# A change to a kernel

A Trainium2 kernel in Tile for eight cores. Each change is traced through the code before it is run; then its result is given, and at the end why.

## The inputs

From the reference program:

~~~python
kernel_name = 'mk_adj_resnorm_d2_adj_r2_2e3fe5'
~~~

The reference program's inputs, by name, type and shape, before any split over the cores:

~~~text
x: bfloat16 [5120, 64]
adj: bfloat16 [5120, 5120]
L0_gnn_W_u: bfloat16 [64, 64]
L0_gnn_diag_u: bfloat16 [2048]
L0_gnn_par_u: bfloat16 [2]
L0_gnn_W_i: bfloat16 [64, 64]
L0_gnn_diag_i: bfloat16 [3072]
L0_gnn_par_i: bfloat16 [2]
L0_gnn_ln_gamma: bfloat16 [64]
L0_gnn_ln_beta: bfloat16 [64]
L1_gnn_weights: bfloat16 [4, 64, 64]
L1_gnn_bias: bfloat16 [64]
~~~

## The kernel

This version passes the check below.

~~~python
import concourse.bass as bass
from concourse import mybir
from concourse.masks import make_identity
BF = mybir.dt.bfloat16
F32 = mybir.dt.float32
ALU = mybir.AluOpType
AX = mybir.AxisListType
ACTF = mybir.ActivationFunctionType
GROUPS = [list(range(8))]
EPS = 1e-5
def input_shard_spec():
    ax = ("core_a", "core_b", "hbm")
    return {"adj": (None, ax), "x": (ax, None)}
class Chains:
    def __init__(self, fill=None):
        self.tasks = []
        self.fill = fill
    def add(self, eng, ns, fn, *deps, prio=0):
        ns = ns if isinstance(ns, tuple) else (ns,)
        engs = (eng,) if len(ns) == 1 else tuple(eng)
        self.tasks.append((dict(zip(engs, ns)), fn, deps, prio))
        return len(self.tasks) - 1
    def emit(self):
        free, done, ran, left = {}, {}, {}, list(range(len(self.tasks)))
        def hop(d, eng):
            if ran[d] == eng:
                return {"P": 0, "A": 34}.get(eng, 127)
            return 200 if ran[d] == "P" else 140
        while left:
            cand = []
            for i in left:
                engs, fn, deps, _ = self.tasks[i]
                if all(d in done for d in deps):
                    cand.append(min(
                        (max([free.get(e, 0)] + [done[d] + hop(d, e) for d in deps]) + ns, ns, i, e)
                        for e, ns in engs.items()))
            cand = [(end - ns, i, e, ns) for end, ns, i, e in cand]
            t0, i0, e0, _ = min(cand)
            near = 60 if e0 == "P" else 10
            _, i, t, eng, ns = min((self.tasks[i][3], i, t, e, ns)
                                   for t, i, e, ns in cand if t <= t0 + near and e == e0)
            left.remove(i)
            engs, fn, _, _ = self.tasks[i]
            if eng == "P" and self.fill and free.get("P", 0) and t - free["P"] > 150:
                self.fill(int((t - free["P"] - 100) / 40))
            done[i] = free[eng] = t + ns
            ran[i] = eng
            if len(engs) > 1:
                fn(eng)
            else:
                fn()
def kernel(tc, ins, outs):
    nc = tc.nc
    adj, x, out = ins["adj"], ins["x"], outs[0]
    ENG = {getattr(mybir.EngineType, e) for e in ("PE", "DVE", "Activation", "Pool", "SP")}
    def rows_view(ap2d, m):
        return ap2d.rearrange("(r m p) c -> m p r c", p=128, m=5)[m]
    with tc.sbuf_pool(name="sb", bufs=1) as sb, tc.psum_pool(name="ps", bufs=1) as ps, tc.manual_schedule(engines=ENG):
        V, S, T, G = nc.vector, nc.scalar, nc.tensor, nc.gpsimd
        w2 = sb.tile([64, 2, 64], BF, name="w2")
        Ai = [sb.tile([128, 8, 384], BF, name=f"Ai{m}") for m in range(5)]
        Au = [sb.tile([128, 8, 256], BF, name=f"Au{m}") for m in range(5)]
        xo = sb.tile([128, 5, 64], BF, name="xo")
        dg = sb.tile([40, 128], BF, name="dg")
        par = sb.tile([128, 2, 2], BF, name="par")
        def piece(buf, view, m, lo, hi):
            nc.sync.dma_start(out=buf[m][:, lo:hi, :], in_=rows_view(view, m)[:, lo:hi, :])
        pid = V.partition_id()
        eps = sb.tile([128, 1], F32, name="eps")
        V.memset(eps[:], EPS)
        warm = sb.tile([128, 1], F32, name="warm")
        S.activation(out=warm[:], in_=eps[:], func=ACTF.Abs_reciprocal_sqrt)
        G.dma_start(out=w2[:, 0, :], in_=ins["L0_gnn_W_u"][:, :])
        G.dma_start(out=w2[:, 1, :], in_=ins["L0_gnn_W_i"][:, :])
        G.dma_start(out=dg[16:40, :], in_=ins["L0_gnn_diag_i"][:].rearrange("(g p) -> g p", p=128))
        S.dma_start(out=par[:, 0, :], in_=ins["L0_gnn_par_u"][:].partition_broadcast(128))
        S.dma_start(out=par[:, 1, :], in_=ins["L0_gnn_par_i"][:].partition_broadcast(128))
        adj_u, adj_i = adj[:, 0:256], adj[:, 256:640]
        nc.sync.dma_start(out=xo[:].rearrange("p j f -> p (j f)"), in_=x[:, :].rearrange("(p j) f -> p (j f)", j=5))
        piece(Au, adj_u, 0, 0, 4)
        nc.sync.dma_start(out=dg[0:16, :], in_=ins["L0_gnn_diag_u"][:].rearrange("(g p) -> g p", p=128))
        piece(Au, adj_u, 0, 4, 8)
        piece(Au, adj_u, 1, 0, 8)
        piece(Au, adj_u, 2, 0, 8)
        piece(Au, adj_u, 3, 0, 4)
        def items_of(pid):
            return [nc.s_assert_within(v, 0, 1, skip_runtime_bounds_check_because="0 or 1 for every pid in 0..7")
                    for v in (pid >> 2, ((pid + 1) >> 2) - ((pid + 1) >> 3))]
        item = [bass.ds(i, 1) for i in items_of(pid)]
        idb = sb.tile([128, 128], BF, name="idb")
        make_identity(nc, idb[:])
        sel = sb.tile([40, 5], BF, name="sel")
        V.tensor_copy(out=sel[:], in_=idb[0:40, bass.ds(pid * 5, 5)])
        gam = sb.tile([128, 64], BF, name="gam")
        bet = sb.tile([128, 64], BF, name="bet")
        bia = sb.tile([128, 1, 64], BF, name="bia")
        wl = sb.tile([64, 2, 64], BF, name="wl")
        wl2 = sb.tile([128, 2, 64], BF, name="wl2")
        cc1 = sb.tile([128, 2], F32, name="cc1")
        V.memset(cc1[0:64, 0:1], 1.0)
        V.memset(cc1[64:128, 0:1], 2.0)
        V.memset(cc1[0:64, 1:2], 0.0)
        V.memset(cc1[64:128, 1:2], 4.0)
        x1p = sb.tile([128, 5, 128], BF, name="x1p")
        G.memset(x1p[64:128], 0.0)
        def center(E, out_ap, in_ap, n, name, lo=0, hi=128):
            c = sb.tile([128, n], F32, name=f"cs_{name}")[lo:hi, :]
            V.tensor_reduce(out=c, in_=in_ap, op=ALU.add, axis=AX.X)
            E.tensor_scalar_mul(out=c, in0=c, scalar1=-1.0 / 64)
            for j in range(n):
                E.tensor_scalar_add(out=out_ap[:, j, :], in0=in_ap[:, j, :], scalar1=c[:, j:j + 1])
        w2c = sb.tile([64, 2, 2, 64], BF, name="w2c")
        V.tensor_scalar_add(out=w2c[:, :, 1, :], scalar1=-1.0 / 64,
                            in0=idb[0:64, 0:64].rearrange("p (o f) -> p o f", o=1).to_broadcast([64, 2, 64]))
        ws = sb.tile([64, 2], F32, name="ws")
        V.tensor_reduce(out=ws[:], in_=w2[:], op=ALU.add, axis=AX.X)
        V.tensor_scalar_mul(out=ws[:], in0=ws[:], scalar1=-1.0 / 64)
        for j, i in enumerate(item):
            V.tensor_scalar_add(out=w2c[:, j, 0, :], in0=w2[:, i, :].rearrange("p j f -> p (j f)"), scalar1=ws[:, i])
        def dummies(n):
            w = ps.tile([128, 64], F32, name="wrm", tag="tac")
            for _ in range(n):
                T.matmul(w[:], lhsT=idb[:], rhs=idb[:, 0:64], start=True, stop=True)
        ATi = [sb.tile([128, 3, 8, 128], BF, name=f"ATi{m}") for m in range(5)]
        ATu = [sb.tile([128, 2, 8, 128], BF, name=f"ATu{m}") for m in range(5)]
        e_own = [sb.tile([128, n, 64], BF, name=f"e_own{n}") for n in (2, 3)]
        e_all = [sb.tile([128, 8, n, 64], BF, name=f"e_all{n}") for n in (2, 3)]
        ki, ku = [2, 3, 4], [0, 1]
        pairs = (("tp0", "tp1"), ("acc3", "acc4"), ("acc0", "acc1"))
        def Acol(m, d, k):
            return Au[m][:, d, 128 * k:128 * k + 128] if k < 2 else Ai[m][:, d, 128 * (k - 2):128 * (k - 1)]
        def transposes(m, ks, AT, k0, tags, evacs, ds=range(8)):
            n, nd, H = len(ks), len(ds), len(tags)
            R = 128 // H
            pl = [ps.tile([128, n, nd, R], BF, name="pth", tag=t) for t in tags]
            for i, k in enumerate(ks):
                for j, d in enumerate(ds):
                    a = Acol(m, d, k)
                    for h in range(H):
                        s = slice(R * h, R * h + R)
                        T.transpose(pl[h][:, i, j, :], a[s, :], idb[s, s])
            for h in range(H):
                dst = AT[m][:, ks[0] - k0:ks[0] - k0 + n, ds[0]:ds[0] + nd, R * h:R * h + R]
                src = pl[h][:]
                if nd == 8:
                    dst, src = dst.rearrange("p k d c -> p (k d) c"), src.rearrange("p k d c -> p (k d) c")
                if evacs[h] == "v":
                    V.tensor_copy(out=dst, in_=src)
                else:
                    S.copy(out=dst, in_=src)
        def S1(t, m, ks, k0, ds=range(8)):
            for d in ds:
                for k in ks:
                    T.matmul(t[:, k - k0, :], lhsT=Acol(m, d, k), rhs=e_all[m >= 2][:, d, m - 2 * (m >= 2), :],
                             start=(m == 0 and d == 0 and k == ks[0]), stop=(m == 4 and d == 7),
                             skip_group_check=True)
        def AT(k, m, d):
            return ATu[m][:, k, d, :] if k < 2 else ATi[m][:, k - 2, d, :]
        def unit(acc, m, k, b, first, last):
            for d in range(8):
                T.matmul(acc[m][:, d, :], lhsT=AT(k, m, d), rhs=b(k), start=(first and d == 0),
                         stop=last, skip_group_check=True)
        cls = ((0, slice(0, 2)), (1, slice(2, 5)))
        xT = sb.tile([64, 128, 5], BF, name="xT")
        pxt = ps.tile([64, 5, 128], BF, name="pxt", tag="acc3")
        psd = ps.tile([128, 5], F32, name="psd", tag="acc4")
        pe_ = [ps.tile([128, n, 2, 64], F32, name="pe_", tag=t) for n, t in ((2, "acc2"), (3, "acc1"))]
        xc = sb.tile([128, 5, 64], F32, name="xc")
        sc = sb.tile([128, 2], F32, name="sc")
        sd = sb.tile([128, 5], F32, name="sd")
        for j in range(5):
            T.transpose(pxt[:, j, :], xo[:, j, :], idb[:])
        T.matmul(psd[:], lhsT=dg[:], rhs=sel[:], start=True, stop=True)
        S.copy(out=xT[:].rearrange("f p j -> f j p"), in_=pxt[:])
        V.tensor_mul(out=sc[:], in0=par[:, :, 0], in1=par[:, :, 1])
        for j, ms in enumerate((slice(0, 1), slice(1, 5))):
            V.tensor_scalar_mul(out=sd[:, ms], in0=psd[:, ms], scalar1=sc[:, item[j]])
        xTr = xT[:].rearrange("f p j -> f (p j)")
        for j, ms in cls:
            for m in range(ms.start, ms.stop):
                T.matmul(pe_[j][:, m - ms.start, :, :], lhsT=xTr[:, 128 * m:128 * m + 128],
                         rhs=w2c[:, int(m > 0), :, :], start=(m == ms.start), stop=True, skip_group_check=True)
            S.copy(out=xc[:, ms, :], in_=pe_[j][:, :, 1, :])
            for i in range(ms.stop - ms.start):
                m = ms.start + i
                V.scalar_tensor_tensor(out=e_own[j][:, i, :], in0=pe_[j][:, i, 0, :], scalar=sd[:, m:m + 1],
                                       in1=xc[:, m, :], op0=ALU.mult, op1=ALU.add)
            if j == 0:
                V.tensor_copy(out=Au[3][0:1, 4, 0:2], in_=e_own[0][0:1, 1, 0:2])
        def T_users(m):
            transposes(m, ku, ATu, 0, pairs[m % 3], "va")
        T_users(0)
        dummies(12)
        with tc.collective(replica_groups=GROUPS, shared_outs=[e[:] for e in e_all], sems=2) as cc:
            for j in range(2):
                cc.remote_dma_broadcast_einops(e_all[j][:], e_own[j][:], remote_sem=cc.sems[j],
                                               repeat="R p m f -> S p R m f")
            for j in range(2):
                cc.wait_inc(cc.sems[j], 16, acquire=[e_all[j][:]])
        piece(Au, adj_u, 3, 4, 8)
        for m in range(4, 5):
            piece(Au, adj_u, m, 0, 8)
        for m in range(4):
            for h in ((0, 8),) if m < 2 else ((0, 4), (4, 8)):
                piece(Ai, adj_i, m, *h)
        for d in range(0, 8, 2):
            piece(Ai, adj_i, 4, d, d + 2)
        bt = sb.tile([128, 5, 64], BF, name="bt")
        b2 = lambda k: bt[:, k, :]
        tau = ps.tile([128, 2, 64], F32, name="tau", tag="tac")
        T_users(1)
        T_users(2)
        S1(tau, 0, ku, 0)
        S1(tau, 1, ku, 0)
        S1(tau, 2, ku, 0)
        T_users(3)
        S1(tau, 3, ku, 0)
        S1(tau, 4, ku, 0)
        V.tensor_copy(out=bt[:, 0:2, :], in_=tau[:])
        T_users(4)
        xb = sb.tile([128, 5, 64], F32, name="xb")
        betc = sb.tile([128, 1, 64], F32, name="betc")
        wst = [sb.tile([n, 1, 64], F32, name=f"wst{i}") for i, n in enumerate((64, 128, 128))]
        wc0 = sb.tile([128, 1, 64], BF, name="wc0")
        wc1 = sb.tile([128, 1, 64], BF, name="wc1")
        bic = sb.tile([128, 1, 64], BF, name="bic")
        wq = sb.tile([128, 1, 64], BF, name="wq")
        def const_bias():
            center(V, bic[:], bia[:], 1, "bia")
        def const_b0():
            V.memset(wc0[64:128], 0.0)
            V.tensor_sub(out=wst[0][:, 0, :], in0=wl[:, 0, :], in1=wl[:, 1, :])
            V.tensor_add(out=wst[0][:, 0, :], in0=wst[0][:, 0, :], in1=idb[0:64, 0:64])
            center(V, wc0[0:64], wst[0][:], 1, "w0", 0, 64)
        def const_b1():
            lo = slice(0, 64)
            V.tensor_scalar_mul(out=wst[1][:, 0, :], in0=wl2[:, 0, :], scalar1=cc1[:, 0:1])
            V.scalar_tensor_tensor(out=wst[1][lo, 0, :], in0=wl2[lo, 1, :], scalar=-3.0, in1=wst[1][lo, 0, :],
                                   op0=ALU.mult, op1=ALU.add)
            center(V, wc1[:], wst[1][:], 1, "w1")
        def const_b3():
            V.tensor_scalar_mul(out=wst[2][:, 0, :], in0=wl2[:, 1, :], scalar1=cc1[:, 1:2])
            center(V, wq[:], wst[2][:], 1, "wq")
        acc, tac = [], None
        def users_units(m):
            acc.append(ps.tile([128, 8, 64], F32, name=f"acc{m}", tag=f"acc{m}"))
            for k in ku:
                unit(acc, m, k, b2, first=(k == 0), last=False)
        def T_items(m, h, pair):
            transposes(m, ki, ATi, 2, pairs[pair], "va", range(4 * h, 4 * h + 4))
        for m in range(3):
            users_units(m)
        for m in range(4):
            T_items(m, 0, 0)
            T_items(m, 1, 1)
            if tac is None:
                tac = ps.tile([128, 3, 64], F32, name="tac", tag="tac")
            S1(tac, m, ki, 2)
            if m == 0:
                V.memset(gam[0:1, 0:2], 0.0)
                G.dma_start(out=gam[:], in_=ins["L0_gnn_ln_gamma"][:].partition_broadcast(128))
                G.dma_start(out=bet[:], in_=ins["L0_gnn_ln_beta"][:].partition_broadcast(128))
                G.dma_start(out=bia[:, 0, :], in_=ins["L1_gnn_bias"][:].partition_broadcast(128))
                w4 = ins["L1_gnn_weights"]
                G.dma_start(out=wl[:], in_=w4[0:3:2, :, :].rearrange("a i o -> i a o"))
                G.dma_start(out=wl2[0:64, :, :], in_=w4[1:4:2, :, :].rearrange("a i o -> i a o"))
                G.dma_start(out=wl2[64:128, :, :], in_=w4[2:4, :, :].rearrange("a i o -> i a o"))
        for d in range(0, 8, 2):
            S1(tac, 4, ki, 2, range(d, d + 2))
            if d == 2:
                T_items(4, 0, 0)
        V.tensor_copy(out=bt[:, 2:5, :], in_=tac[:])
        T_items(4, 1, 1)
        center(V, betc[:], bet[:].rearrange("p (o f) -> p o f", o=1), 1, "bet")
        for j in range(5):
            V.scalar_tensor_tensor(out=xb[:, j, :], in0=xc[:, j, :], scalar=2.0, in1=betc[:, 0, :],
                                   op0=ALU.mult, op1=ALU.add)
        const_b3()
        X = sb.tile([128, 5, 3, 64], BF, name="X")
        Q = sb.tile([128, 5, 64], BF, name="Q")
        rv = {s: [sb.tile([128, 8, 64], BF, name=f"rv{s}_{m}") for m in range(5)] for s in (2, 3, 4, 5)}
        og = [sb.tile([32, 8, 4, 64], BF, name=f"og{m}") for m in range(5)]
        stat = sb.tile([128, 8, 5], F32, name="stat")
        junk = sb.tile([128, 5, 64], BF, name="junk")
        gh = sb.tile([128, 5, 64], F32, name="gh")
        junk2 = sb.tile([128, 5, 64], F32, name="junk2")
        y2 = sb.tile([128, 5, 64], F32, name="y2")
        zzT = sb.tile([128, 5, 128], BF, name="zzT")
        oo = [sb.tile([128, 64], BF, name=f"oo{m}") for m in range(5)]
        SS, RS, RR, GS, SS2, RS2, RR2, NB = range(8)
        def st(m, i, n=1):
            return stat[:, i, m:m + n]
        ch = Chains()
        bank = dict(enumerate(acc))
        shared = [r[:] for q in rv.values() for r in q] + [o[:] for o in og]
        with tc.collective(replica_groups=GROUPS, shared_outs=shared, sems=25) as cc:
            def sem(s, m):
                return cc.sems[5 * (s - 2) + m]
            def send(s, m, after, both=False):
                P = sb.tile([128, 8, 64], BF, name=f"P{s}_{m}")
                def push():
                    cc.remote_dma_broadcast_einops(rv[s][m][:], P[:], remote_sem=sem(s, m),
                                                   rearrange="R p S f -> S p R f")
                engs = ("AV", (478, 598)) if both else ("A", (478, ))
                if not isinstance(after, dict):
                    pieces = [(P[:], m, after)]
                else:
                    engs = ("AV", (270, 300))
                    pieces = [(P[:, 4 * h:4 * h + 4, :], (m, h), after[h]) for h in range(2)]
                e = [ch.add(*engs, lambda eng="A", o=o, i=i: copy_on(eng, o, bank[i][:]), *a, prio=-1)
                     for o, i, a in pieces]
                g = ch.add("G", 100, push, *e)
                n = ch.add(f"N{s}{m}", 680, lambda: cc.wait_inc(sem(s, m), 16, acquire=[rv[s][m][:]]), g)
                return e, n
            def copy_on(eng, out_ap, in_ap):
                if eng == "A":
                    S.copy(out=out_ap, in_=in_ap)
                else:
                    V.tensor_copy(out=out_ap, in_=in_ap)
            def new_bank(m, shape, name):
                bank[m] = ps.tile(shape, F32, name=name, tag=f"acc{m}")
            def h_unit(m, k):
                if k == 0:
                    new_bank(m, [128, 8, 64], f"acc{m}")
                unit(bank, m, k, b2, first=(k == 0), last=(k == 4))
            def h_units(m):
                after = [ch.add("P", 264, lambda m=m, k=k: h_unit(m, k)) for k in ((ku + ki) if m > 2 else ki)]
                evacd[m], arrive[m] = send(2, m, after)
            def fold_pe(m):
                new_bank(m, [128, 64], f"hps{m}")
                for r in range(8):
                    T.matmul(bank[m][:], lhsT=idb[:], rhs=rv[2][m][:, r, :], start=(r == 0), stop=(r == 7))
            arrive, evacd, hfold = {}, {}, {}
            def h_fold(m):
                hfold[m] = ch.add("P", 264, lambda m=m: fold_pe(m), arrive[m], *evacd[m], prio=-1)
            for m in range(3):
                h_units(m)
            for m in range(3):
                h_fold(m)
            for m in (3, 4):
                h_units(m)
                h_fold(m)
            x1, bank_free = {}, {"tac": ()}
            for m in range(5):
                f = hfold[m]
                g = ch.add("V", 143, lambda m=m: V.tensor_tensor_reduce(
                    out=gh[:, m, :], in0=bank[m][:], in1=gam[:], scale=-1.0 / 64, scalar=0.0, op0=ALU.mult, op1=ALU.add,
                    accum_out=st(m, GS)), f)
                a = ch.add("A", 200, lambda m=m: S.activation(out=junk[:, m, :], in_=bank[m][:], func=ACTF.Square,
                                                              accum_out=st(m, SS)), f, g)
                bank_free[m] = (a, g)
                g = ch.add("V", 163, lambda m=m: V.tensor_scalar(
                    out=gh[:, m, :], in0=gh[:, m, :], scalar1=-64.0, scalar2=st(m, GS), op0=ALU.mult, op1=ALU.add), g)
                a = ch.add("A", 190, lambda m=m: S.activation(out=st(m, RR), in_=st(m, SS), func=ACTF.Abs_reciprocal_sqrt,
                                                              bias=eps[:], scale=1.0 / 64), a)
                y = ch.add("V", 196, lambda m=m: V.scalar_tensor_tensor(
                    out=y2[:, m, :], in0=gh[:, m, :], scalar=st(m, RR), in1=xb[:, m, :],
                    op0=ALU.mult, op1=ALU.add), a, g)
                a = ch.add("V", 143, lambda m=m: V.tensor_tensor_reduce(
                    out=junk2[:, m, :], in0=y2[:, m, :], in1=y2[:, m, :], scale=1.0, scalar=0.0, op0=ALU.mult,
                    op1=ALU.add, accum_out=st(m, SS2)), y)
                a = ch.add("A", 190, lambda m=m: S.activation(out=st(m, RR2), in_=st(m, SS2), func=ACTF.Abs_reciprocal_sqrt,
                                                              bias=eps[:], scale=1.0 / 64), a)
                x1[m] = ch.add("V", 135, lambda m=m: V.tensor_mul(
                    out=X[:, m, 0, :], in0=y2[:, m, :], in1=st(m, RR2).to_broadcast([128, 64])), a)
            def step(s, b, ready, mo, early, groups, split):
                order = [(m, k) for k, c in enumerate(early) for m in mo[:c]]
                i = 0
                for g in groups:
                    order += [(m, k) for k in range(5) for m in mo[i:i + g] if (m, k) not in order]
                    i += g
                tail = [(m, k) for m, k in order if m == split][len(early):] if groups[-1] == 1 and split == mo[-1] else []
                seq = []
                for m, k in order:
                    if m != split:
                        seq.append((m, k, None))
                    elif (m, k) not in tail:
                        seq += [(m, k, 0), (m, k, 1)]
                seq += [(m, k, h) for h in range(2) for m, k in tail]
                n, out, units = {}, {}, {}
                def go(m, k, h):
                    i = m if h is None else (m, h)
                    n[i] = n.get(i, 0) + 1
                    if n[i] == 1:
                        if h is None:
                            new_bank(m, [128, 8, 64], f"acc{s}_{m}")
                        else:
                            bank[i] = ps.tile([128, 4, 64], F32, name=f"acc{s}_{m}{h}", tag=f"acc{m}" if h else "tac")
                    for d in range(8) if h is None else range(4 * h, 4 * h + 4):
                        T.matmul(bank[i][:, d if h is None else d % 4, :], lhsT=AT(k, m, d), rhs=b(k),
                                 start=(n[i] == 1 and d in (0, 4 * (h or 0))), stop=(n[i] == 5), skip_group_check=True)
                for m, k, h in seq:
                    u = units.setdefault(m, {}).setdefault(h, [])
                    u.append(ch.add("P", 264 if h is None else 132, lambda m=m, k=k, h=h: go(m, k, h), ready[k],
                                    *bank_free["tac" if h == 0 else m]))
                    if sum(map(len, units[m].values())) == (5 if h is None else 10):
                        e, out[m] = send(s, m, u if h is None else units[m], s != 4)
                        if h is None:
                            bank_free[m] = e
                        else:
                            bank_free["tac"], bank_free[m] = e[:1], e
                return out
            def fold(out_ap, r):
                with nc.allow_low_precision(reason="fp32 fold, rounded once to the bf16 matmul operand"):
                    V.tensor_reduce(out=out_ap, in_=r[:].rearrange("p r f -> p f r"), op=ALU.add, axis=AX.X)
            def folds(s, arrived, dst):
                return {m: ch.add("V", 602, lambda m=m: fold(dst(m), rv[s][m]), arrived[m]) for m in arrived}
            M5 = MO = list(range(5))
            arrived = step(3, lambda k: X[:, k, 0, :], x1, M5, [5, 5], [2, 1, 1, 1], 0)
            z1 = folds(3, arrived, lambda m: X[:, m, 1, :])
            free = {}
            def x1T():
                free["px"] = ps.tile([64, 5, 128], BF, name="px", tag="tp0")
                for m in range(5):
                    T.transpose(free["px"][:, m, :], X[:, m, 0, :], idb[:])
            x1_T = ch.add("P", 330, x1T, *x1.values())
            x1_T = ch.add("AV", (584, 400), lambda e: copy_on(e, x1p[0:64], free["px"][:]), x1_T, z1[4])
            w0 = ch.add("V", 1100, const_b0, x1[4])
            wb = ch.add("V", 550, const_bias, w0, z1[4])
            arrived = step(4, lambda k: X[:, k, 1, :], z1, M5, [5, 3], [1] * 5, 0)
            z2 = folds(4, arrived, lambda m: X[:, m, 2, :])
            w1 = ch.add("V", 1150, const_b1, z1[4])
            free["tp0"] = (x1_T,)
            q, zz = {}, {}
            for m in M5:
                tag = ("tp1", "tp0")[m % 2]
                pz = {}
                def z_T(m=m, tag=tag, pz=pz):
                    ch.fill = None
                    pz[0] = ps.tile([128, 128], F32, name=f"pz{m}", tag=tag)
                    T.matmul(pz[0][:], lhsT=X[:, m, 1:3, :].rearrange("p a f -> p (a f)"), rhs=idb[:],
                             start=True, stop=True)
                def z_q(m=m, tag=tag, pz=pz):
                    pz[1] = ps.tile([128, 64], F32, name=f"pq{m}", tag=tag)
                    T.matmul(pz[1][:], lhsT=zzT[:, m, :], rhs=wq[:, 0, :], start=True, stop=True)
                a = ch.add("P", 66, z_T, z2[m], *free.get(tag, ()), prio=-1)
                zz[m] = ch.add("AV", (160, 200), lambda e, m=m, pz=pz: copy_on(e, zzT[:, m, :], pz[0][:]), a)
                a = ch.add("P", 33, z_q, zz[m], prio=-1)
                q[m] = ch.add("AV", (160, 135), lambda e, m=m, pz=pz: copy_on(e, Q[:, m, :], pz[1][:]), a)
                free[tag] = (q[m],)
            arrived = step(5, lambda k: Q[:, k, :], q, MO, [5, 5], [2, 1, 1, 1], 4)
            def y_head(out_ap, m, first, last, skip):
                T.matmul(out_ap, lhsT=idb[:], rhs=bic[:, 0, :], start=first, stop=False, skip_group_check=skip)
                T.matmul(out_ap, lhsT=zzT[:, m, :], rhs=wc1[:, 0, :], start=False, stop=False, skip_group_check=skip)
                T.matmul(out_ap, lhsT=x1p[:, m, :], rhs=wc0[:, 0, :], start=False, stop=last, skip_group_check=skip)
            def y_bank(m):
                new_bank(m, [128, 64], f"yps{m}")
                y_head(bank[m][:], m, True, False, False)
            def y_fold(m):
                for r in range(8):
                    T.matmul(bank[m][:], lhsT=idb[:], rhs=rv[5][m][:, r, :], start=False, stop=(r == 7))
            def normalize(m, src, dep, n=1):
                a = ch.add("A", 190, lambda: S.activation(out=st(m, RR, n), in_=st(m, SS, n), func=ACTF.Abs_reciprocal_sqrt,
                                                          bias=eps[:], scale=1.0 / 64), *dep)
                def fin(e, c):
                    if e == "A":
                        S.activation(out=oo[c][:], in_=src(c), func=ACTF.Copy, scale=st(c, RR))
                    else:
                        V.tensor_mul(out=oo[c][:], in0=src(c), in1=st(c, RR).to_broadcast([128, 64]))
                    cc.remote_dma_broadcast_einops(
                        og[c][:], oo[c][:].rearrange_multi_partition("(q a) f -> q a f", a=4), remote_sem=sem(6, c),
                        repeat="R q a f -> S q R a f")
                for c in range(m, m + n):
                    ch.add("AV", (230, 140), lambda e, c=c: fin(e, c), a)
            for m in MO:
                h = ch.add("P", 99, lambda m=m: y_bank(m), x1_T, zz[m], wb, w1, *bank_free[m])
                a = ch.add("P", 264, lambda m=m: y_fold(m), arrived[m], h)
                a = ch.add("A", 200, lambda m=m: S.activation(
                    out=junk[:, m, :], in_=bank[m][:], func=ACTF.Square, accum_out=st(m, SS)), a)
                normalize(m, lambda m: bank[m][:], [a])
            ch.emit()
            for m in MO:
                cc.wait_inc(sem(6, m), 16, acquire=[og[m][:]])
        for m, e in zip(MO, (nc.sync, nc.scalar, nc.sync, nc.scalar, nc.sync)):
            rows = out[:, :].rearrange("(r t q a) c -> t q r (a c)", r=8, t=5, a=4)[m]
            e.dma_start(out=rows, in_=og[m][:].rearrange("q r a f -> q r (a f)"))
~~~

## The check

Each version is built for the chip and then run in the instruction-level simulator with its race detector on. The run must end, and the outputs must be finite and agree with the reference within bounds. A version can fail by a data race, a semaphore race, a deadlock, NaN or inf, wrong values, a read of memory that it has not written, or a refusal by the build. The simulator fills memory that was never written with NaN and refuses most reads of bytes that still belong to an earlier tile. Tile gives a tile its slot at its first write; tiles of one tag take their slots in the order in which the code first writes them, while other ready work may be reordered; a deadlock over slots is found when the kernel is built.

## Change 1, to the kernel above

~~~diff
--- before.py
+++ after.py
@@ -340,6 +340,7 @@
             for m in (3, 4):
                 h_units(m)
                 h_fold(m)
+            last = {}
             x1, bank_free = {}, {"tac": ()}
             for m in range(5):
                 f = hfold[m]
@@ -394,6 +395,7 @@
                     u.append(ch.add("P", 264 if h is None else 132, lambda m=m, k=k, h=h: go(m, k, h), ready[k],
                                     *bank_free["tac" if h == 0 else m]))
                     if sum(map(len, units[m].values())) == (5 if h is None else 10):
+                        last[s] = u[-1:]
                         e, out[m] = send(s, m, u if h is None else units[m], s != 4)
                         if h is None:
                             bank_free[m] = e
@@ -409,33 +411,40 @@
             arrived = step(3, lambda k: X[:, k, 0, :], x1, M5, [5, 5], [2, 1, 1, 1], 0)
             z1 = folds(3, arrived, lambda m: X[:, m, 1, :])
             free = {}
-            def x1T():
-                free["px"] = ps.tile([64, 5, 128], BF, name="px", tag="tp0")
-                for m in range(5):
-                    T.transpose(free["px"][:, m, :], X[:, m, 0, :], idb[:])
-            x1_T = ch.add("P", 330, x1T, *x1.values())
-            x1_T = ch.add("AV", (584, 400), lambda e: copy_on(e, x1p[0:64], free["px"][:]), x1_T, z1[4])
             w0 = ch.add("V", 1100, const_b0, x1[4])
             wb = ch.add("V", 550, const_bias, w0, z1[4])
             arrived = step(4, lambda k: X[:, k, 1, :], z1, M5, [5, 3], [1] * 5, 0)
             z2 = folds(4, arrived, lambda m: X[:, m, 2, :])
             w1 = ch.add("V", 1150, const_b1, z1[4])
-            free["tp0"] = (x1_T,)
+            def x1T(m):
+                if m == 0:
+                    free["px"] = ps.tile([64, 4, 128], F32, name="px", tag="tac")
+                T.matmul(free["px"][:, m, :], lhsT=X[:, m, 0, :], rhs=idb[:], start=(m == 0), stop=True,
+                         skip_group_check=True)
+            x1_T = [ch.add("P", 66, lambda m=m: x1T(m), *last[4], *bank_free["tac"]) for m in range(4)]
+            x1_T = ch.add("AV", (478, 598), lambda e: copy_on(e, x1p[0:64, 0:4, :], free["px"][:]), *x1_T, prio=1)
+            bank_free["tac"] = (x1_T,)
             q, zz = {}, {}
             for m in M5:
                 tag = ("tp1", "tp0")[m % 2]
                 pz = {}
                 def z_T(m=m, tag=tag, pz=pz):
                     ch.fill = None
-                    pz[0] = ps.tile([128, 128], F32, name=f"pz{m}", tag=tag)
-                    T.matmul(pz[0][:], lhsT=X[:, m, 1:3, :].rearrange("p a f -> p (a f)"), rhs=idb[:],
-                             start=True, stop=True)
+                    pz[0] = ps.tile([128, 2, 128], F32, name=f"pz{m}", tag=tag)
+                    T.matmul(pz[0][:, 0, :], lhsT=X[:, m, 1:3, :].rearrange("p a f -> p (a f)"), rhs=idb[:],
+                             start=True, stop=True, skip_group_check=True)
+                    if m == 4:
+                        T.matmul(pz[0][0:64, 1, :], lhsT=X[:, m, 0, :], rhs=idb[:], start=False, stop=True,
+                                 skip_group_check=True)
                 def z_q(m=m, tag=tag, pz=pz):
                     pz[1] = ps.tile([128, 64], F32, name=f"pq{m}", tag=tag)
                     T.matmul(pz[1][:], lhsT=zzT[:, m, :], rhs=wq[:, 0, :], start=True, stop=True)
                 a = ch.add("P", 66, z_T, z2[m], *free.get(tag, ()), prio=-1)
-                zz[m] = ch.add("AV", (160, 200), lambda e, m=m, pz=pz: copy_on(e, zzT[:, m, :], pz[0][:]), a)
-                a = ch.add("P", 33, z_q, zz[m], prio=-1)
+                zz[m] = ch.add("AV", (160, 200), lambda e, m=m, pz=pz: copy_on(e, zzT[:, m, :], pz[0][:, 0, :]), a)
+                if m == 4:
+                    x1_4 = ch.add("AV", (160, 200), lambda e, pz=pz: copy_on(e, x1p[0:64, 4, :], pz[0][0:64, 1, :]), a,
+                                  prio=1)
+                a = ch.add("P", 33, z_q, zz[m], *([x1_4] if m == 4 else []), prio=-1)
                 q[m] = ch.add("AV", (160, 135), lambda e, m=m, pz=pz: copy_on(e, Q[:, m, :], pz[1][:]), a)
                 free[tag] = (q[m],)
             arrived = step(5, lambda k: Q[:, k, :], q, MO, [5, 5], [2, 1, 1, 1], 4)
@@ -463,7 +472,7 @@
                 for c in range(m, m + n):
                     ch.add("AV", (230, 140), lambda e, c=c: fin(e, c), a)
             for m in MO:
-                h = ch.add("P", 99, lambda m=m: y_bank(m), x1_T, zz[m], wb, w1, *bank_free[m])
+                h = ch.add("P", 99, lambda m=m: y_bank(m), x1_T, x1_4, zz[m], wb, w1, *bank_free[m])
                 a = ch.add("P", 264, lambda m=m: y_fold(m), arrived[m], h)
                 a = ch.add("A", 200, lambda m=m: S.activation(
                     out=junk[:, m, :], in_=bank[m][:], func=ACTF.Square, accum_out=st(m, SS)), a)
~~~

### Trace

1. The diff, hunk by hunk.
 - `last = {}`: a Python dict filled while tasks are declared.
 - `last[s] = u[-1:]` in `step`: records the newest unit task of the destination that has just completed.
 - The old `x1T` (bf16 transposes, tag `tp0`) is gone. The new one makes four matmuls into `px`, `[64, 4, 128]` F32, tag `tac`, followed by a copy into `x1p[0:64, 0:4, :]`. `bank_free["tac"]` becomes `(x1_T,)`, and `free["tp0"]` is no longer seeded.
 - `z_T`: `pz` becomes `[128, 2, 128]` F32. For m=4 a second matmul goes to `[0:64, 1, :]`, and the new copy `x1_4` fills `x1p[0:64, 4, :]`. `z_q` for m=4 waits on `x1_4`.
 - `y_bank` gains the dependency `x1_4`.

2. Sizes and banks. `px` is 4·128·4 = 2048 bytes per partition, exactly one bank. `pz` is 2·128·4 = 1024 bytes. The PSUM tags remain `tac`, `tp0`, `tp1` and `acc0` to `acc4` (`acc2` included), eight banks in all. No tile outgrows its bank, and SBUF gains nothing.

3. Operands of `x1T`. `lhsT=X[:, m, 0, :]` is `[128, 64]` and `rhs=idb[:]` is `[128, 128]`, so the output is `[64, 128]`, matching `free["px"][:, m, :]`. Both inputs are bf16 and the output is F32 in PSUM. Multiplying by the identity and rounding back to bf16 reproduces the bf16 values. The copy has `[64, 4, 128]` on both sides. ScalarE and VectorE may both read PSUM and write SBUF.

4. Does the missing `start` on m=1..3 add onto old data? m=0 has start=True. The Trainium skill's PSUM page says this clears the written bits of the whole 2 KiB bank over the quadrants written, here partitions 0..63. Columns 128..511 therefore have clear bits, and m=1, 2, 3 each overwrite their own 128 columns. That holds only if m=0 is issued first. The four tasks share identical dependencies, `*last[4], *bank_free["tac"]`, and identical priority and cost, so their start times are equal at every selection. `min((prio, i, ...))` takes the lowest index, so m=0 goes first. A `prio=-1` task may come between them, but it writes another bank. The tile is also created in the m=0 call, so `free["px"]` exists for the others.

5. What is `last[4]`? Step 4 has early `[5, 3]`, groups `[1]*5`, split 0. The order is k=0 for m=0..4, k=1 for m=0..2, then the remaining k of m=0, m=1 and so on to m=4. `tail` is empty because split 0 differs from `mo[-1]`=4. The condition fires for m=0 at ten half units, then at five units each for m=1..4. The last assignment is m=4, k=4. That task depends on `z1[4]`, which depends on step 3's m=4 arrival and so on all five `x1` tasks. Every `X[:, m, 0, :]` is written, in emission order, before `x1T` reads it.

6. Is the `tac` slot free for `px`? Step 4's split tile `acc4_00` sits on `tac`. `send` returns two copy tasks, and `bank_free["tac"]` is `e[:1]`, the copy of half 0. That copy needs all five half-0 units, so `px` follows both the writes and the read of `acc4_00`. The next `tac` tile is `acc5_40` in step 5, split 4. Its half-0 units take `*bank_free["tac"]`, now `(x1_T,)`. At that time `x1_T` is the copy task, since the name was rebound before the assignment. The slot order is `acc4_00`, `px`, `acc5_40`, with each reader emitted before the next writer.

7. Can `prio=1` on the copy strand step 5? The emitter ranks only tasks whose dependencies are done and always removes one, so a low priority delays the task and cannot block it. `x1_T` depends only on the four matmuls, and nothing there leads back to step 5. Each engine queue follows one topological order, so no cycle arises.

8. The dropped `free["tp0"]`. `tp0` was last used by `T_items(4, 0, 0)`, whose copies are written in the program before `ch.emit()`. The first `pz` on `tp0` is m=1 with `free.get(tag, ())` empty, and nothing remains to be read from an earlier tile. m=3 then waits for `q[1]`.

9. `z_T` for m=4. The index 4%2=0 gives `tp1`. The first matmul has start=True and writes columns 0..127 of all four quadrants, clearing the bank's bits first. The second has start=False and writes columns 128..255 on partitions 0..63. Its bits are clear, so it overwrites. Both run back to back in one task. The output `[64, 128]` fits `pz[0][0:64, 1, :]`. For m=0..3, slice 1 is never written, but `zz` reads only `[:, 0, :]`, so no NaN is taken in.

10. Could `pq4` take the slot while `x1_4` still reads `pz4`? Both are on `tp1`. `z_q` for m=4 has `*([x1_4] if m == 4 else [])` beside `zz[m]`, so both readers are emitted first. The lambda binds `pz=pz`, m=4's own dict, and `pz[0]` is not replaced by `pz[1]`.

11. `zz[4]` and `x1_4` may land on A and V with no edge between them in the task list, both reading one bank. The PSUM page counts two reads by two engines on one bank and quadrant as a collision. Here both read the same tile, and Tile serializes any same-bank pair of two engines within a tensor, so the second carries a wait. This closes.

12. Readers of `x1p`. `y_head` reads `x1p[:, m, :]` over 128 partitions. Rows 64..127 come from `G.memset(x1p[64:128], 0.0)`, rows 0..63 of m=0..3 from `x1_T`, and rows 0..63 of m=4 from `x1_4`. `y_bank` lists both. `x1_4` is bound in the m=4 trip, before the `for m in MO` loop uses it. The two copies write disjoint columns.

13. Removed and moved lines: `w0`, `wb` and `w1` keep their dependencies, and `y_bank` still lists `wb` and `w1`. Remote sends, `sem(s, m)` numbers and `rv` buffers are untouched. The parameter `last` in `unit` and `y_head` is local and does not disturb the dict.

14. Weighing: no fault is left. The riskiest new access is the pair of reads of `pz4` around its slot's reuse by `pq4`. It is closed by the `x1_4` dependency of `z_q` and by same-bank serialization. The start-less matmuls rest on the index tie-break of step 4, which holds. The forecast is a pass.

Verdict before the run: it passes the check (chance of passing: 91 in 100).

### Result

The version passed the check.

## Why change 1 passed

A near version read memory that it had not written, or went out of bounds:

~~~text
concourse.bass_interp.WorkerFailure: Worker process crashed during simulation: 1 (exit code 1), 2 (exit code 1), 4 (exit code 1), 6 (exit code 1), 7 (exit code 1), 8 (exit code 1)
Worker 1 raised RuntimeError: Attempt to read data for psum tensor pz4_1867 (id: 75) accessed memory that's potentially conflicting with
- pq2_1815 (line 440, id: 69)
(The other workers' errors are in this exception's `raised`, and on stderr.)
~~~

From that version to this one:

~~~diff
--- before.py
+++ after.py
@@ -432,9 +432,9 @@
                     ch.fill = None
                     pz[0] = ps.tile([128, 2, 128], F32, name=f"pz{m}", tag=tag)
+                    T.matmul(pz[0][:, 0, :], lhsT=X[:, m, 1:3, :].rearrange("p a f -> p (a f)"), rhs=idb[:],
+                             start=True, stop=True, skip_group_check=True)
                     if m == 4:
-                        T.matmul(pz[0][0:64, 1, :], lhsT=X[:, m, 0, :], rhs=idb[:], start=True, stop=True,
+                        T.matmul(pz[0][0:64, 1, :], lhsT=X[:, m, 0, :], rhs=idb[:], start=False, stop=True,
                                  skip_group_check=True)
-                    T.matmul(pz[0][:, 0, :], lhsT=X[:, m, 1:3, :].rearrange("p a f -> p (a f)"), rhs=idb[:],
-                             start=(m < 4), stop=True, skip_group_check=True)
                 def z_q(m=m, tag=tag, pz=pz):
                     pz[1] = ps.tile([128, 64], F32, name=f"pq{m}", tag=tag)
~~~

The easiest place to break is `z_T` for m=4, where two matmuls of different heights share one bank. The rule is on the Trainium skill's PSUM page: a first matmul clears the written bits of the whole 2 KiB bank, but only over the 32-partition quadrants that its output touches. A later matmul without the flag adds where a bit is set and overwrites where it is clear.

In this version the matmul into `pz[0][:, 0, :]` comes first with `start=True`. It covers all four quadrants, so the following `start=False` write to `pz[0][0:64, 1, :]` finds clear bits in columns 128 to 255 and overwrites.

The near version put the 64-partition matmul first with `start=True`, which cleared only quadrants 0 and 1. Its 128-partition matmul then had `start=(m < 4)`, false for m=4. Quadrants 2 and 3 still held the bits of columns 0 to 63 that `pq2`, the previous tile on `tp1`, had set, so that matmul had to add onto `pq2`'s bytes. The message names exactly this pair: `pz4` conflicting with `pq2`.

The slot order is sound too: `z_q` for m=4 waits for both `zz[m]` and `x1_4`. In `px`, the m=0 matmul carries the only start, and all four outputs have the same 64 partitions.

The trace in hindsight. The forecast was right. Step 9 decided it: it states that the starting matmul clears "all four quadrants" before the 64-partition one, which is the difference from the near version. Step 4 applies the same rule to `px`, and steps 6 and 10 close the slot reuse. The result agrees with the emitter's tie-break in step 4 and the same-bank ordering of two readers in step 11; the latter's behaviour on a chip is not run. Step 14 ranked the reuse of `pz4`'s slot above the start flags, and the near version's run shows that the flags and the order of the two matmuls are a live risk.

To carry over. When matmuls of different partition heights share a PSUM bank and only one carries `start=True`, check that it is issued first and that its output touches every 32-partition quadrant the others write; otherwise the rest add onto an earlier tile's data wherever its written bits are still set.
